# Weight buffers and their split, and the final layer norm moved between the Pool and Vector engines, in a two-layer graph-attention kernel

A Trainium2 kernel in raw Bass, reviewed for correctness before it was run.

## The reference

~~~python
import numpy as np
import jax
import jax.numpy as jnp
def _softmax(x, axis=-1):
    return jax.nn.softmax(x, axis=axis)
def _gelu(x):
    return jax.nn.gelu(x, approximate=True)
def _silu(x):
    return jax.nn.silu(x)
def _sigmoid(x):
    return jax.nn.sigmoid(x)
def _layernorm(x, axis=-1, eps=1e-05):
    m = jnp.mean(x, axis=axis, keepdims=True)
    v = jnp.var(x, axis=axis, keepdims=True)
    return (x - m) / jnp.sqrt(v + eps)
def _scatter_add(tgt, idx, src, axis=0):
    return tgt.at[idx].add(src)
def _segment_sum(src, seg, n):
    return jax.ops.segment_sum(src, seg, n)
kernel_name = 'mk_adj_resnorm_d1_adj_r2_e16536'
def setup_inputs(seed: int=0):
    np.random.seed(seed)
    _w = jnp.asarray
    def _rec_inputs():
        import jax
        import jax.numpy as jnp
        _gk = jax.random.key(seed)
        x = -0.0002928 + 1 * jax.random.normal(jax.random.fold_in(_gk, 1), (2048, 256), jnp.float32)
        _a = jax.random.bernoulli(jax.random.fold_in(_gk, 2), 0.00390625, (2048, 2048))
        _a = jnp.logical_or(_a, jnp.swapaxes(_a, -1, -2))
        _a = jnp.logical_or(_a, jnp.eye(2048, dtype=bool))
        _af = _a.astype(jnp.float32)
        adj = _af
        return (x, adj)
    x, adj = _rec_inputs()
    def _L0_gnn_setup():
        import jax, jax.numpy as jnp
        import numpy as np
        N = 4096
        D = 256
        L = 2
        NEG_SLOPE = 0.01
        def _gat_layer(x, W, adj):
            proj = x @ W
            Wh, Ws = jnp.split(proj, 2, axis=-1)
            scores = Wh @ Ws.T
            a = jax.nn.softmax(scores, axis=-1) * adj
            out = a @ Wh
            out = out + x
            return jax.nn.leaky_relu(out, NEG_SLOPE)
        key = jax.random.key(seed)
        k1, k2, k3 = jax.random.split(key, 3)
        inputs = jax.random.normal(k1, (N, D), dtype=jnp.float32)
        adj = jax.random.randint(k2, (N, N), 0, 2).astype(jnp.float32)
        W_stack = jax.random.normal(k3, (L, D, 2 * D), dtype=jnp.float32) * (1.0 / np.sqrt(D))
        return {'inputs': inputs, 'adj': adj, 'W_stack': W_stack}
    _L0_gnn_all = _L0_gnn_setup()
    _L0_gnn_in = {k: v for k, v in _L0_gnn_all.items() if k in ('W_stack',)}
    del _L0_gnn_all
    return {'x': x, 'adj': adj, 'L0_gnn_W_stack': _L0_gnn_in['W_stack']}
def reference(x, adj, L0_gnn_W_stack):
    import jax
    import jax.numpy as jnp
    def _L0_gnn_ref(inputs, adj, W_stack):
        import jax, jax.numpy as jnp
        import numpy as np
        N = 4096
        D = 256
        L = 2
        NEG_SLOPE = 0.01
        def _gat_layer(x, W, adj):
            proj = x @ W
            Wh, Ws = jnp.split(proj, 2, axis=-1)
            scores = Wh @ Ws.T
            a = jax.nn.softmax(scores, axis=-1) * adj
            out = a @ Wh
            out = out + x
            return jax.nn.leaky_relu(out, NEG_SLOPE)
        x = inputs
        for l in range(W_stack.shape[0]):
            x = _gat_layer(x, W_stack[l], adj)
        return x
    x = _layernorm(x + _L0_gnn_ref(x, adj, L0_gnn_W_stack), axis=-1)
    return x
_drawn_inputs = setup_inputs
def setup_inputs(seed=0):
    import zlib
    import numpy as np
    out = dict(_drawn_inputs(seed))
    spreads = {}
    factors = {}
    for name, (base, spread) in spreads.items():
        noise = np.random.default_rng([zlib.crc32(name.encode()), seed]).standard_normal(out[name].shape)
        drawn = base * np.exp(spread * noise) if base else spread * noise
        out[name] = jnp.asarray(drawn.astype(out[name].dtype))
    for name, factor in factors.items():
        out[name] = (out[name] * factor).astype(out[name].dtype)
    return out
~~~

## The kernel before

This version passed the check below.

~~~python
from contextlib import ExitStack
import concourse.bass as bass
from concourse import mybir
F32 = mybir.dt.float32
F32R = mybir.dt.float32r
ALU = mybir.AluOpType
ACT = mybir.ActivationFunctionType
AX_X = mybir.AxisListType.X
P = 128
BANK = 512
NEG_SLOPE = 0.01
EPS = 1e-05
def gat_resnorm_kernel(nc: bass.Bass, x: bass.AP, adj: bass.AP, W: bass.AP, out: bass.AP):
    N, D = x.shape
    L = W.shape[0]
    T = N // P
    K = D // P
    C = N // BANK
    Q = C
    JB = BANK // P
    TP_BANKS = 3
    BANK_OF_GROUP = [q % TP_BANKS for q in range(Q)]
    assert K == 2 and C == 4 and T % 2 == 0 and T >= 8 and 2 * D == BANK
    x_dram = x.rearrange("(t p) d -> t p d", p=P)
    adj_dram = adj.rearrange("(t p) n -> t p n", p=P)
    out_dram = out.rearrange("(t p) d -> t p d", p=P)
    w_dram = W.rearrange("l (k p) c -> l p k c", p=P)
    with ExitStack() as ctx:
        def sb(name, shape, dt=F32):
            return ctx.enter_context(nc.sbuf_tensor(name, shape, dt))
        def sem(name):
            return ctx.enter_context(nc.semaphore(name))
        scores = ctx.enter_context(nc.psum_tensor("scores", [P, C, BANK], F32))
        tp = ctx.enter_context(nc.psum_tensor("tp", [P, TP_BANKS, BANK], F32))
        pv = ctx.enter_context(nc.psum_tensor("pv", [P, BANK], F32))
        ident = sb("ident", [P, P])
        w_raw = sb("w_raw", [P, K, 2 * D])
        w_hi = sb("w_hi", [P, L, K, 2 * D], F32R)
        w_lo = sb("w_lo", [P, L, K, 2 * D], F32R)
        x_all = sb("x_all", [P, L, T, D])
        x_stage = sb("x_stage", [P, 2, D])
        xT_hi = sb("xT_hi", [P, 2, K, P], F32R)
        xT_lo = sb("xT_lo", [P, 2, K, P], F32R)
        proj = sb("proj", [P, 2, 2 * D])
        wh = sb("wh", [P, T, 2 * D], F32R)
        whT = sb("whT", [P, T, K, P])
        whT_hi = sb("whT_hi", [P, 2, K, P], F32R)
        whT_lo = sb("whT_lo", [P, 2, K, P], F32R)
        wsT_hi = sb("wsT_hi", [P, K, N], F32R)
        wsT_lo = sb("wsT_lo", [P, K, N], F32R)
        adj_sb = sb("adj_sb", [P, 2, N])
        probs = sb("probs", [P, 2, N])
        probsT_hi = sb("probsT_hi", [P, Q, BANK], F32R)
        probsT_lo = sb("probsT_lo", [P, Q, BANK], F32R)
        bank_max = sb("bank_max", [P, 2, C])
        neg_max = sb("neg_max", [P, 2])
        row_sum = sb("row_sum", [P, 2])
        inv_sum = sb("inv_sum", [P, 2])
        pv_lo = sb("pv_lo", [P, 2, D])
        pv_res = sb("pv_res", [P, 2, D])
        pv_sum = sb("pv_sum", [P, 2, D])
        x_last = sb("x_last", [P, 2, D])
        resid = sb("resid", [P, 2, D])
        stats = sb("stats", [P, 2, nc.vector.BN_STATS_DIM])
        mean_var = sb("mean_var", [P, 2, 2])
        var_eps = sb("var_eps", [P, 2])
        inv_std = sb("inv_std", [P, 2])
        minus_half = sb("minus_half", [P, 1])
        normed = sb("normed", [P, 2, D])
        w_loaded = sem("w_loaded")
        x_loaded = [sem("x_loaded0"), sem("x_loaded1")]
        adj_loaded = [sem("adj_loaded0"), sem("adj_loaded1")]
        out_stored = [sem("out_stored0"), sem("out_stored1")]
        consts_ready = sem("consts_ready")
        w_hi_ready = sem("w_hi_ready")
        w_split = sem("w_split")
        x_staged = sem("x_staged")
        xT_ready = sem("xT_ready")
        xT_hi_ready = sem("xT_hi_ready")
        xT_split = sem("xT_split")
        proj_ready = sem("proj_ready")
        proj_copied = sem("proj_copied")
        wh_hi_ready = sem("wh_hi_ready")
        wh_split = sem("wh_split")
        wT_ready = sem("wT_ready")
        wsT_hi_ready = sem("wsT_hi_ready")
        wT_split = sem("wT_split")
        whT_hi_ready = sem("whT_hi_ready")
        whT_split = sem("whT_split")
        scores_ready = sem("scores_ready")
        bank_max_ready = sem("bank_max_ready")
        neg_max_ready = sem("neg_max_ready")
        probs_ready = sem("probs_ready")
        inv_sum_ready = sem("inv_sum_ready")
        masked = sem("masked")
        probsT_ready = sem("probsT_ready")
        probsT_hi_ready = sem("probsT_hi_ready")
        probsT_split = sem("probsT_split")
        pv_ready = sem("pv_ready")
        pv_lo_ready = sem("pv_lo_ready")
        pv_res_ready = sem("pv_res_ready")
        pv_sum_ready = sem("pv_sum_ready")
        x_next_ready = sem("x_next_ready")
        resid_ready = sem("resid_ready")
        stats_ready = sem("stats_ready")
        mean_var_ready = sem("mean_var_ready")
        var_eps_ready = sem("var_eps_ready")
        inv_std_ready = sem("inv_std_ready")
        normed_ready = sem("normed_ready")
        block = ctx.enter_context(nc.Block())
        @block.sync
        def _(sp):
            def load_x(t, b):
                sp.dma_start(x_all[:, 0, t, :], x_dram[t]).then_inc(x_loaded[b], 16)
            def load_adj(t, b):
                sp.dma_start(adj_sb[:, b, :], adj_dram[t]).then_inc(adj_loaded[b], 16)
            def store_out(t, b):
                sp.wait_ge(normed_ready, t + 1)
                sp.dma_start(out_dram[t], normed[:, b, :]).then_inc(out_stored[b], 16)
            load_x(0, 0)
            load_x(1, 1)
            with sp.Fori(1, T // 2) as u:
                for b in range(2):
                    sp.wait_ge(x_staged, 2 * u + b - 1)
                    load_x(2 * u + b, b)
            load_adj(0, 0)
            load_adj(1, 1)
            with sp.Fori(1, T // 2) as u:
                for b in range(2):
                    sp.wait_ge(masked, C * (2 * u + b - 1))
                    load_adj(2 * u + b, b)
            for b in range(2):
                sp.wait_ge(masked, C * (T + b - 1))
                load_adj(b, b)
            for b in range(2):
                sp.wait_ge(masked, C * (T + b + 1))
                load_adj(2 + b, b)
            with sp.Fori(2, T // 2) as u:
                for b in range(2):
                    sp.wait_ge(masked, C * (T + 2 * u + b - 1))
                    load_adj(2 * u + b, b)
                    store_out(2 * u + b - 4, b)
            for t in range(T - 4, T):
                store_out(t, t % 2)
            for b in range(2):
                sp.wait_ge(out_stored[b], 16 * (T // 2))
        @block.gpsimd
        def _(pool):
            nc.gpsimd.memset(ident[:], 0.0).then_inc(consts_ready, 1)
            pool.wait_ge(consts_ready, 1)
            nc.gpsimd.affine_select(out=ident[:], in_=ident[:], compare_op=ALU.not_equal, fill=1.0,
                                    base=0, pattern=[[-1, P]], channel_multiplier=1).then_inc(consts_ready, 1)
            nc.gpsimd.memset(minus_half[:], -0.5).then_inc(consts_ready, 1)
            def stage_x(l, t, b, reuse):
                g = l * T + t
                if l == 0:
                    pool.wait_ge(x_loaded[b], 16 * ((t - b) // 2 + 1) if isinstance(t, int) else 8 * (t - b) + 16)
                else:
                    pool.wait_ge(x_next_ready, t + 1)
                if reuse:
                    pool.wait_ge(xT_ready, g - 1)
                nc.gpsimd.tensor_copy(x_stage[:, b, :], x_all[:, l, t, :]).then_inc(x_staged, 1)
            def add_x(l, t, b):
                g = l * T + t
                pool.wait_ge(pv_lo_ready, g + 1)
                nc.gpsimd.tensor_tensor(pv_res[:, b, :], pv_lo[:, b, :], x_all[:, l, t, :],
                                        ALU.add).then_inc(pv_res_ready, 1)
            def add_resid(t, b, reuse):
                pool.wait_ge(x_next_ready, T * (L - 1) + t + 1)
                if reuse:
                    pool.wait_ge(normed_ready, t - 1)
                nc.gpsimd.tensor_tensor(resid[:, b, :], x_last[:, b, :], x_all[:, 0, t, :],
                                        ALU.add).then_inc(resid_ready, 1)
            def normalise(t, b, reuse):
                pool.wait_ge(mean_var_ready, t + 1)
                nc.gpsimd.tensor_scalar(var_eps[:, b:b + 1], mean_var[:, b, 1:2], EPS, None,
                                        ALU.add).then_inc(var_eps_ready, 1)
                pool.wait_ge(var_eps_ready, t + 1)
                nc.gpsimd.tensor_tensor(inv_std[:, b:b + 1], var_eps[:, b:b + 1], minus_half[:],
                                        ALU.pow).then_inc(inv_std_ready, 1)
                pool.wait_ge(inv_std_ready, t + 1)
                if reuse:
                    pool.wait_ge(out_stored[b], 8 * (t - b))
                nc.gpsimd.tensor_scalar(normed[:, b, :], resid[:, b, :], mean_var[:, b, 0:1],
                                        inv_std[:, b:b + 1], ALU.subtract, ALU.mult).then_inc(normed_ready, 1)
            for l in range(L):
                last = l == L - 1
                stage_x(l, 0, 0, l > 0)
                stage_x(l, 1, 1, l > 0)
                with pool.Fori(1, T // 2) as u:
                    for b in range(2):
                        stage_x(l, 2 * u + b, b, True)
                if not last:
                    with pool.Fori(0, T // 2) as u:
                        for b in range(2):
                            add_x(l, 2 * u + b, b)
                else:
                    add_x(l, 0, 0)
                    add_resid(0, 0, False)
                    add_x(l, 1, 1)
                    add_resid(1, 1, False)
                    normalise(0, 0, False)
                    add_x(l, 2, 0)
                    add_resid(2, 0, True)
                    normalise(1, 1, False)
                    add_x(l, 3, 1)
                    add_resid(3, 1, True)
                    normalise(2, 0, True)
                    with pool.Fori(2, T // 2) as u:
                        for b in range(2):
                            add_x(l, 2 * u + b, b)
                            add_resid(2 * u + b, b, True)
                            normalise(2 * u + b - 1, 1 - b, True)
                    normalise(T - 1, 1, True)
        @block.scalar
        def _(act):
            for l in range(L):
                if l > 0:
                    act.wait_ge(w_split, l)
                act.dma_start(w_raw[:], w_dram[l]).then_inc(w_loaded, 16)
                if l == 0:
                    continue
            def proj_evac(l, t, b, reuse, tail):
                g = l * T + t
                act.wait_ge(proj_ready, g + 1)
                if reuse:
                    act.wait_ge(wT_ready, g - 1)
                    act.wait_ge(wh_split, g - 1)
                nc.scalar.copy(proj[:, b, :], scores[:, b, :]).then_inc(proj_copied, 1)
            def xT_evac(l, t, b, reuse):
                g = l * T + t
                act.wait_ge(xT_ready, g + 1)
                if reuse:
                    act.wait_ge(proj_ready, g - 1)
                nc.scalar.copy(xT_hi[:, b, :, :], tp[:, b, 0:D].rearrange("p (k i) -> p k i", k=K)
                               ).then_inc(xT_hi_ready, 1)
            def wT_evac(l, t, b):
                g = l * T + t
                act.wait_ge(wT_ready, g + 1)
                nc.scalar.copy(wsT_hi[:, :, bass.ts(t, P)],
                               scores[:, 2 + b, D:2 * D].rearrange("p (k i) -> p k i", k=K)
                               ).then_inc(wsT_hi_ready, 1)
            def scale_pv_lo(l, t, b):
                g = l * T + t
                act.wait_ge(pv_ready, g + 1)
                act.wait_ge(inv_sum_ready, g + 1)
                nc.scalar.activation(pv_lo[:, b, :], pv[:, D:2 * D], ACT.Copy,
                                     scale=inv_sum[:, b:b + 1]).then_inc(pv_lo_ready, 1)
            def probsT_round(l, t, q):
                act.wait_ge(probsT_ready, Q * (l * T + t) + q + 1)
                nc.scalar.copy(probsT_hi[:, q, :], tp[:, BANK_OF_GROUP[q], :]).then_inc(probsT_hi_ready, 1)
            def exponentials(l, t, b):
                g = l * T + t
                act.wait_ge(neg_max_ready, g + 1)
                nc.scalar.activation(probs[:, b, :], scores[:, :, :].rearrange("p c n -> p (c n)"), ACT.Exp,
                                     bias=neg_max[:, b:b + 1], accum_out=row_sum[:, b:b + 1]
                                     ).then_inc(probs_ready, 1)
            for l in range(L):
                again = l > 0
                xT_evac(l, 0, 0, again)
                xT_evac(l, 1, 1, again)
                proj_evac(l, 0, 0, again, False)
                xT_evac(l, 2, 0, True)
                proj_evac(l, 1, 1, again, False)
                wT_evac(l, 0, 0)
                with act.Fori(1, T // 2 - 1) as u:
                    for b in range(2):
                        xT_evac(l, 2 * u + b + 1, 1 - b, True)
                        proj_evac(l, 2 * u + b, b, True, False)
                        wT_evac(l, 2 * u + b - 1, 1 - b)
                xT_evac(l, T - 1, 1, True)
                proj_evac(l, T - 2, 0, True, False)
                wT_evac(l, T - 3, 1)
                proj_evac(l, T - 1, 1, True, False)
                wT_evac(l, T - 2, 0)
                wT_evac(l, T - 1, 1)
                exponentials(l, 0, 0)
                for q in range(Q):
                    probsT_round(l, 0, q)
                exponentials(l, 1, 1)
                with act.Fori(1, T // 2) as u:
                    for b in range(2):
                        s = 2 * u + b
                        scale_pv_lo(l, s - 2, b)
                        for q in range(Q):
                            probsT_round(l, s - 1, q)
                        exponentials(l, s, b)
                scale_pv_lo(l, T - 2, 0)
                for q in range(Q):
                    probsT_round(l, T - 1, q)
                scale_pv_lo(l, T - 1, 1)
        @block.vector
        def _(dve):
            def split_w(l):
                dve.wait_ge(w_loaded, 16 * (l + 1))
                nc.vector.tensor_copy(w_hi[:, l, :, :], w_raw[:]).then_inc(w_hi_ready, 1)
                dve.wait_ge(w_hi_ready, l + 1)
                nc.vector.tensor_tensor(w_lo[:, l, :, :], w_raw[:], w_hi[:, l, :, :].bitcast(F32),
                                        ALU.subtract).then_inc(w_split, 1)
            def xT_rest(l, t, b):
                g = l * T + t
                dve.wait_ge(xT_hi_ready, g + 1)
                nc.vector.tensor_tensor(xT_lo[:, b, :, :], tp[:, b, 0:D].rearrange("p (k i) -> p k i", k=K),
                                        xT_hi[:, b, :, :].bitcast(F32), ALU.subtract).then_inc(xT_split, 1)
            def split_wh(l, t, b):
                g = l * T + t
                dve.wait_ge(proj_copied, g + 1)
                nc.vector.tensor_copy(wh[:, t, 0:D], proj[:, b, 0:D]).then_inc(wh_hi_ready, 1)
                dve.wait_ge(wh_hi_ready, g + 1)
                nc.vector.tensor_tensor(wh[:, t, D:2 * D], proj[:, b, 0:D], wh[:, t, 0:D].bitcast(F32),
                                        ALU.subtract).then_inc(wh_split, 1)
            def wT_rest(l, t, b):
                g = l * T + t
                dve.wait_ge(wsT_hi_ready, g + 1)
                halves = scores[:, 2 + b, :].rearrange("p (h k i) -> p h k i", h=2, k=K)
                nc.vector.tensor_copy(whT[:, t, :, :], halves[:, 0])
                nc.vector.tensor_tensor(wsT_lo[:, :, bass.ts(t, P)], halves[:, 1],
                                        wsT_hi[:, :, bass.ts(t, P)].bitcast(F32),
                                        ALU.subtract).then_inc(wT_split, 1)
            def split_whT(l, t, b, reuse):
                g = l * T + t
                if reuse:
                    dve.wait_ge(scores_ready, C * (g - 1))
                nc.vector.tensor_copy(whT_hi[:, b, :, :], whT[:, t, :, :]).then_inc(whT_hi_ready, 1)
                dve.wait_ge(whT_hi_ready, g + 1)
                nc.vector.tensor_tensor(whT_lo[:, b, :, :], whT[:, t, :, :], whT_hi[:, b, :, :].bitcast(F32),
                                        ALU.subtract).then_inc(whT_split, 1)
            def maximum(l, t, b, c):
                dve.wait_ge(scores_ready, C * (l * T + t) + c + 1)
                nc.vector.tensor_reduce(bank_max[:, b, c:c + 1], scores[:, c, :], AX_X,
                                        ALU.max).then_inc(bank_max_ready, 1)
            def negate_max(l, t, b):
                dve.wait_ge(bank_max_ready, C * (l * T + t + 1))
                nc.vector.tensor_reduce(neg_max[:, b:b + 1], bank_max[:, b, :], AX_X, ALU.max,
                                        negate=True).then_inc(neg_max_ready, 1)
            def mask(l, t, b):
                g = l * T + t
                dve.wait_ge(probs_ready, g + 1)
                dve.wait_ge(adj_loaded[b], 8 * (g - b) + 16)
                for c in range(C):
                    cols = slice(c * BANK, (c + 1) * BANK)
                    nc.vector.tensor_tensor(probs[:, b, cols], probs[:, b, cols], adj_sb[:, b, cols],
                                            ALU.mult).then_inc(masked, 1)
                nc.vector.reciprocal(inv_sum[:, b:b + 1], row_sum[:, b:b + 1]).then_inc(inv_sum_ready, 1)
            def probsT_rest(l, t, q):
                dve.wait_ge(probsT_hi_ready, Q * (l * T + t) + q + 1)
                nc.vector.tensor_tensor(probsT_lo[:, q, :], tp[:, BANK_OF_GROUP[q], :],
                                        probsT_hi[:, q, :].bitcast(F32), ALU.subtract
                                        ).then_inc(probsT_split, 1)
            def epilogue(l, t, b, reuse):
                g = l * T + t
                dve.wait_ge(pv_res_ready, g + 1)
                nc.vector.scalar_tensor_tensor(out=pv_sum[:, b, :], in0=pv[:, 0:D], scalar=inv_sum[:, b:b + 1],
                                               in1=pv_res[:, b, :], op0=ALU.mult, op1=ALU.add
                                               ).then_inc(pv_sum_ready, 1)
                dve.wait_ge(pv_sum_ready, g + 1)
                if l < L - 1:
                    dst = x_all[:, l + 1, t, :]
                else:
                    dst = x_last[:, b, :]
                    if reuse:
                        dve.wait_ge(resid_ready, t - 1)
                nc.vector.scalar_tensor_tensor(out=dst, in0=pv_sum[:, b, :], scalar=NEG_SLOPE,
                                               in1=pv_sum[:, b, :], op0=ALU.mult, op1=ALU.max
                                               ).then_inc(x_next_ready, 1)
            def statistics(t, b):
                dve.wait_ge(resid_ready, t + 1)
                nc.vector.bn_stats(stats[:, b, :], resid[:, b, :]).then_inc(stats_ready, 1)
                dve.wait_ge(stats_ready, t + 1)
                nc.vector.bn_aggr(mean_var[:, b, :], stats[:, b, :]).then_inc(mean_var_ready, 1)
            def step(l, s, b, scoring=True, finish=True, norm=True, split=True, reuse=True):
                mask(l, s - 1, 1 - b)
                if finish:
                    epilogue(l, s - 2, b, reuse)
                if split:
                    split_whT(l, s + 1, 1 - b, True)
                if scoring:
                    for c in range(C - 1):
                        maximum(l, s, b, c)
                probsT_rest(l, s - 1, 0)
                probsT_rest(l, s - 1, 1)
                if scoring:
                    maximum(l, s, b, C - 1)
                    negate_max(l, s, b)
                if norm and l == L - 1:
                    statistics(s - 2, b)
                for q in range(2, Q):
                    probsT_rest(l, s - 1, q)
            split_w(0)
            for l in range(L):
                xT_rest(l, 0, 0)
                if l == 0:
                    for later in range(1, L):
                        split_w(later)
                xT_rest(l, 1, 1)
                split_wh(l, 0, 0)
                xT_rest(l, 2, 0)
                split_wh(l, 1, 1)
                wT_rest(l, 0, 0)
                with dve.Fori(1, T // 2 - 1) as u:
                    for b in range(2):
                        xT_rest(l, 2 * u + b + 1, 1 - b)
                        split_wh(l, 2 * u + b, b)
                        wT_rest(l, 2 * u + b - 1, 1 - b)
                xT_rest(l, T - 1, 1)
                split_wh(l, T - 2, 0)
                wT_rest(l, T - 3, 1)
                split_whT(l, 0, 0, l > 0)
                split_whT(l, 1, 1, l > 0)
                split_wh(l, T - 1, 1)
                wT_rest(l, T - 2, 0)
                wT_rest(l, T - 1, 1)
                for c in range(C):
                    maximum(l, 0, 0, c)
                negate_max(l, 0, 0)
                step(l, 1, 1, finish=False, norm=False)
                step(l, 2, 0, reuse=False)
                step(l, 3, 1, reuse=False)
                with dve.Fori(2, T // 2 - 1) as u:
                    for b in range(2):
                        step(l, 2 * u + b, b)
                step(l, T - 2, 0)
                step(l, T - 1, 1, split=False)
                step(l, T, 0, scoring=False, split=False)
                epilogue(l, T - 1, 1, True)
                if l == L - 1:
                    statistics(T - 1, 1)
        @block.tensor
        def _(pe):
            def transpose_x(l, t, b, reuse):
                g = l * T + t
                pe.wait_ge(x_staged, g + 1)
                if reuse:
                    pe.wait_ge(xT_split, g - 1)
                for k in range(K):
                    mm = nc.tensor.transpose(tp[:, b, k * P:(k + 1) * P], x_stage[:, b, k * P:(k + 1) * P],
                                             ident[:])
                mm.then_inc(xT_ready, 1)
            def project(l, t, b, reuse):
                g = l * T + t
                pe.wait_ge(xT_split, g + 1)
                if reuse:
                    pe.wait_ge(proj_copied, g - 1)
                for k in range(K):
                    nc.tensor.matmul(scores[:, b, :], xT_hi[:, b, k, :], w_hi[:, l, k, :],
                                     start=(k == 0), stop=False)
                    nc.tensor.matmul(scores[:, b, :], xT_hi[:, b, k, :], w_lo[:, l, k, :],
                                     start=False, stop=False)
                    mm = nc.tensor.matmul(scores[:, b, :], xT_lo[:, b, k, :], w_hi[:, l, k, :],
                                          start=False, stop=(k == K - 1))
                mm.then_inc(proj_ready, 1)
            def transpose_w(l, t, b, reuse):
                g = l * T + t
                pe.wait_ge(proj_copied, g + 1)
                if reuse:
                    pe.wait_ge(wT_split, g - 1)
                for h in range(2 * K):
                    mm = nc.tensor.transpose(scores[:, 2 + b, h * P:(h + 1) * P],
                                             proj[:, b, h * P:(h + 1) * P], ident[:])
                mm.then_inc(wT_ready, 1)
            def score(l, t, b, c):
                for k in range(K):
                    cols = slice(c * BANK, (c + 1) * BANK)
                    nc.tensor.matmul(scores[:, c, :], whT_hi[:, b, k, :], wsT_hi[:, k, cols],
                                     start=(k == 0), stop=False)
                    nc.tensor.matmul(scores[:, c, :], whT_hi[:, b, k, :], wsT_lo[:, k, cols],
                                     start=False, stop=False)
                    mm = nc.tensor.matmul(scores[:, c, :], whT_lo[:, b, k, :], wsT_hi[:, k, cols],
                                          start=False, stop=(k == K - 1))
                mm.then_inc(scores_ready, 1)
            def transpose_probs(l, t, b, q):
                g = l * T + t
                pe.wait_ge(masked, C * g + q + 1)
                bank = BANK_OF_GROUP[q]
                if q >= TP_BANKS:
                    pe.wait_ge(probsT_split, Q * g + q - TP_BANKS + 1)
                elif not (isinstance(t, int) and g == 0):
                    held = max(r for r in range(Q) if BANK_OF_GROUP[r] == bank)
                    pe.wait_ge(probsT_split, Q * (g - 1) + held + 1)
                for j in range(JB):
                    lhs = probs[:, b, (q * JB + j) * P:(q * JB + j + 1) * P]
                    mm = nc.tensor.transpose(tp[:, bank, j * P:(j + 1) * P], lhs, ident[:])
                mm.then_inc(probsT_ready, 1)
            def weigh(l, t, q):
                g = l * T + t
                pe.wait_ge(probsT_split, Q * g + q + 1)
                if q == 0 and not (isinstance(t, int) and g == 0):
                    pe.wait_ge(pv_sum_ready, g)
                for j in range(JB):
                    first, final = q == 0 and j == 0, q == Q - 1 and j == JB - 1
                    rows = q * JB + j
                    hi, lo = (a[:, q, j * P:(j + 1) * P] for a in (probsT_hi, probsT_lo))
                    def with_lo():
                        nc.tensor.matmul(pv[:, 0:D], lo, wh[:, rows, 0:D], start=False, stop=False)
                    if final:
                        with_lo()
                    mm = nc.tensor.matmul(pv[:, :], hi, wh[:, rows, :], start=first, stop=final)
                    if not final:
                        with_lo()
                if q == Q - 1:
                    mm.then_inc(pv_ready, 1)
            def step(l, s, b):
                g = l * T + s
                pe.wait_ge(whT_split, g + 1)
                pe.wait_ge(probs_ready, g)
                for c in range(C - 1):
                    score(l, s, b, c)
                transpose_probs(l, s - 1, 1 - b, 0)
                transpose_probs(l, s - 1, 1 - b, 1)
                score(l, s, b, C - 1)
                value_rest(l, s - 1, 1 - b)
            def value_rest(l, t, b):
                transpose_probs(l, t, b, 2)
                weigh(l, t, 0)
                transpose_probs(l, t, b, 3)
                for q in range(1, Q):
                    weigh(l, t, q)
            pe.wait_ge(consts_ready, 2)
            for l in range(L):
                again = l > 0
                transpose_x(l, 0, 0, again)
                transpose_x(l, 1, 1, again)
                pe.wait_ge(w_split, l + 1)
                project(l, 0, 0, again)
                transpose_x(l, 2, 0, True)
                project(l, 1, 1, again)
                transpose_w(l, 0, 0, again)
                with pe.Fori(1, T // 2 - 1) as u:
                    for b in range(2):
                        transpose_x(l, 2 * u + b + 1, 1 - b, True)
                        project(l, 2 * u + b, b, True)
                        transpose_w(l, 2 * u + b - 1, 1 - b, True)
                transpose_x(l, T - 1, 1, True)
                project(l, T - 2, 0, True)
                transpose_w(l, T - 3, 1, True)
                project(l, T - 1, 1, True)
                transpose_w(l, T - 2, 0, True)
                transpose_w(l, T - 1, 1, True)
                pe.wait_ge(whT_split, l * T + 1)
                pe.wait_ge(wh_split, (l + 1) * T)
                pe.wait_ge(wT_split, (l + 1) * T)
                for c in range(C):
                    score(l, 0, 0, c)
                step(l, 1, 1)
                with pe.Fori(1, T // 2) as u:
                    for b in range(2):
                        step(l, 2 * u + b, b)
                transpose_probs(l, T - 1, 1, 0)
                transpose_probs(l, T - 1, 1, 1)
                value_rest(l, T - 1, 1)
_INS = ['x', 'adj', 'L0_gnn_W_stack']
_OUTS = [((2048, 256), 'float32')]
def kernel(**inputs):
    import numpy as _np
    import concourse.bacc as _bacc
    from concourse import mybir as _mybir
    from concourse.bass_utils import run_bass_kernel_spmd as _run
    nc = _bacc.Bacc("TRN2", target_bir_lowering=False, num_devices=1)
    arrays, args = {}, []
    for name in _INS:
        a = _np.ascontiguousarray(inputs[name])
        arrays[f"in_{name}_dram"] = a
        args.append(nc.dram_tensor(f"in_{name}_dram", a.shape, _mybir.dt.from_np(a.dtype), kind="ExternalInput").ap())
    for i, (shape, dtype) in enumerate(_OUTS):
        dt = _mybir.dt.from_np(_np.dtype(dtype))
        args.append(nc.dram_tensor(f"out_{i}_dram", shape, dt, kind="ExternalOutput").ap())
    gat_resnorm_kernel(nc, *args)
    r = _run(nc, [arrays], core_ids=[0])
    got = tuple(r.results[0][f"out_{i}_dram"] for i in range(len(_OUTS)))
    return got[0]
~~~

## The change

The raw weights of both layers now load at once into separate halves of `w_raw`, each with its own semaphore. `w_hi` and `w_lo` hold one layer at a time and are refilled after the earlier layer's projections, which saves SBUF and takes the second split off the start of the kernel. In the layer norm, Pool keeps only the small inverse standard deviation (variance plus an `eps` tile, then a power). The full-width subtract and multiply runs on the Vector engine one step later, and `bn_aggr` is set behind a `probsT_rest`.

~~~diff
--- before.py
+++ after.py
@@ -33,11 +33,11 @@
         scores = ctx.enter_context(nc.psum_tensor("scores", [P, C, BANK], F32))
         tp = ctx.enter_context(nc.psum_tensor("tp", [P, TP_BANKS, BANK], F32))
         pv = ctx.enter_context(nc.psum_tensor("pv", [P, BANK], F32))
         ident = sb("ident", [P, P])
-        w_raw = sb("w_raw", [P, K, 2 * D])
-        w_hi = sb("w_hi", [P, L, K, 2 * D], F32R)
-        w_lo = sb("w_lo", [P, L, K, 2 * D], F32R)
+        w_raw = sb("w_raw", [P, L, K, 2 * D])
+        w_hi = sb("w_hi", [P, K, 2 * D], F32R)
+        w_lo = sb("w_lo", [P, K, 2 * D], F32R)
         x_all = sb("x_all", [P, L, T, D])
         x_stage = sb("x_stage", [P, 2, D])
         xT_hi = sb("xT_hi", [P, 2, K, P], F32R)
         xT_lo = sb("xT_lo", [P, 2, K, P], F32R)
@@ -65,10 +65,11 @@
         mean_var = sb("mean_var", [P, 2, 2])
         var_eps = sb("var_eps", [P, 2])
         inv_std = sb("inv_std", [P, 2])
         minus_half = sb("minus_half", [P, 1])
+        eps = sb("eps", [P, 1])
         normed = sb("normed", [P, 2, D])
-        w_loaded = sem("w_loaded")
+        w_loaded = [sem(f"w_loaded{l}") for l in range(L)]
         x_loaded = [sem("x_loaded0"), sem("x_loaded1")]
         adj_loaded = [sem("adj_loaded0"), sem("adj_loaded1")]
         out_stored = [sem("out_stored0"), sem("out_stored1")]
         consts_ready = sem("consts_ready")
@@ -150,8 +151,10 @@
             pool.wait_ge(consts_ready, 1)
             nc.gpsimd.affine_select(out=ident[:], in_=ident[:], compare_op=ALU.not_equal, fill=1.0,
                                     base=0, pattern=[[-1, P]], channel_multiplier=1).then_inc(consts_ready, 1)
             nc.gpsimd.memset(minus_half[:], -0.5).then_inc(consts_ready, 1)
+            nc.gpsimd.memset(eps[:], EPS).then_inc(consts_ready, 1)
+            pool.wait_ge(consts_ready, 4)
             def stage_x(l, t, b, reuse):
                 g = l * T + t
                 if l == 0:
                     pool.wait_ge(x_loaded[b], 16 * ((t - b) // 2 + 1) if isinstance(t, int) else 8 * (t - b) + 16)
@@ -170,20 +173,15 @@
                 if reuse:
                     pool.wait_ge(normed_ready, t - 1)
                 nc.gpsimd.tensor_tensor(resid[:, b, :], x_last[:, b, :], x_all[:, 0, t, :],
                                         ALU.add).then_inc(resid_ready, 1)
-            def normalise(t, b, reuse):
+            def inverse_std(t, b):
                 pool.wait_ge(mean_var_ready, t + 1)
-                nc.gpsimd.tensor_scalar(var_eps[:, b:b + 1], mean_var[:, b, 1:2], EPS, None,
+                nc.gpsimd.tensor_tensor(var_eps[:, b:b + 1], mean_var[:, b, 1:2], eps[:],
                                         ALU.add).then_inc(var_eps_ready, 1)
                 pool.wait_ge(var_eps_ready, t + 1)
                 nc.gpsimd.tensor_tensor(inv_std[:, b:b + 1], var_eps[:, b:b + 1], minus_half[:],
                                         ALU.pow).then_inc(inv_std_ready, 1)
-                pool.wait_ge(inv_std_ready, t + 1)
-                if reuse:
-                    pool.wait_ge(out_stored[b], 8 * (t - b))
-                nc.gpsimd.tensor_scalar(normed[:, b, :], resid[:, b, :], mean_var[:, b, 0:1],
-                                        inv_std[:, b:b + 1], ALU.subtract, ALU.mult).then_inc(normed_ready, 1)
             for l in range(L):
                 last = l == L - 1
                 stage_x(l, 0, 0, l > 0)
                 stage_x(l, 1, 1, l > 0)
@@ -194,34 +192,24 @@
                     with pool.Fori(0, T // 2) as u:
                         for b in range(2):
                             add_x(l, 2 * u + b, b)
                 else:
-                    add_x(l, 0, 0)
-                    add_resid(0, 0, False)
-                    add_x(l, 1, 1)
-                    add_resid(1, 1, False)
-                    normalise(0, 0, False)
-                    add_x(l, 2, 0)
-                    add_resid(2, 0, True)
-                    normalise(1, 1, False)
-                    add_x(l, 3, 1)
-                    add_resid(3, 1, True)
-                    normalise(2, 0, True)
+                    for t in range(4):
+                        add_x(l, t, t % 2)
+                        if t:
+                            inverse_std(t - 1, 1 - t % 2)
+                        add_resid(t, t % 2, t >= 2)
                     with pool.Fori(2, T // 2) as u:
                         for b in range(2):
                             add_x(l, 2 * u + b, b)
+                            inverse_std(2 * u + b - 1, 1 - b)
                             add_resid(2 * u + b, b, True)
-                            normalise(2 * u + b - 1, 1 - b, True)
-                    normalise(T - 1, 1, True)
+                    inverse_std(T - 1, 1)
         @block.scalar
         def _(act):
             for l in range(L):
-                if l > 0:
-                    act.wait_ge(w_split, l)
-                act.dma_start(w_raw[:], w_dram[l]).then_inc(w_loaded, 16)
-                if l == 0:
-                    continue
-            def proj_evac(l, t, b, reuse, tail):
+                act.dma_start(w_raw[:, l, :, :], w_dram[l]).then_inc(w_loaded[l], 16)
+            def proj_evac(l, t, b, reuse):
                 g = l * T + t
                 act.wait_ge(proj_ready, g + 1)
                 if reuse:
                     act.wait_ge(wT_ready, g - 1)
@@ -258,21 +246,21 @@
             for l in range(L):
                 again = l > 0
                 xT_evac(l, 0, 0, again)
                 xT_evac(l, 1, 1, again)
-                proj_evac(l, 0, 0, again, False)
+                proj_evac(l, 0, 0, again)
                 xT_evac(l, 2, 0, True)
-                proj_evac(l, 1, 1, again, False)
+                proj_evac(l, 1, 1, again)
                 wT_evac(l, 0, 0)
                 with act.Fori(1, T // 2 - 1) as u:
                     for b in range(2):
                         xT_evac(l, 2 * u + b + 1, 1 - b, True)
-                        proj_evac(l, 2 * u + b, b, True, False)
+                        proj_evac(l, 2 * u + b, b, True)
                         wT_evac(l, 2 * u + b - 1, 1 - b)
                 xT_evac(l, T - 1, 1, True)
-                proj_evac(l, T - 2, 0, True, False)
+                proj_evac(l, T - 2, 0, True)
                 wT_evac(l, T - 3, 1)
-                proj_evac(l, T - 1, 1, True, False)
+                proj_evac(l, T - 1, 1, True)
                 wT_evac(l, T - 2, 0)
                 wT_evac(l, T - 1, 1)
                 exponentials(l, 0, 0)
                 for q in range(Q):
@@ -291,12 +279,14 @@
                 scale_pv_lo(l, T - 1, 1)
         @block.vector
         def _(dve):
             def split_w(l):
-                dve.wait_ge(w_loaded, 16 * (l + 1))
-                nc.vector.tensor_copy(w_hi[:, l, :, :], w_raw[:]).then_inc(w_hi_ready, 1)
+                dve.wait_ge(w_loaded[l], 16)
+                if l > 0:
+                    dve.wait_ge(proj_ready, l * T)
+                nc.vector.tensor_copy(w_hi[:], w_raw[:, l, :, :]).then_inc(w_hi_ready, 1)
                 dve.wait_ge(w_hi_ready, l + 1)
-                nc.vector.tensor_tensor(w_lo[:, l, :, :], w_raw[:], w_hi[:, l, :, :].bitcast(F32),
+                nc.vector.tensor_tensor(w_lo[:], w_raw[:, l, :, :], w_hi[:].bitcast(F32),
                                         ALU.subtract).then_inc(w_split, 1)
             def xT_rest(l, t, b):
                 g = l * T + t
                 dve.wait_ge(xT_hi_ready, g + 1)
@@ -365,14 +355,23 @@
                                                ).then_inc(x_next_ready, 1)
             def statistics(t, b):
                 dve.wait_ge(resid_ready, t + 1)
                 nc.vector.bn_stats(stats[:, b, :], resid[:, b, :]).then_inc(stats_ready, 1)
-                dve.wait_ge(stats_ready, t + 1)
+            def aggregate(b):
                 nc.vector.bn_aggr(mean_var[:, b, :], stats[:, b, :]).then_inc(mean_var_ready, 1)
-            def step(l, s, b, scoring=True, finish=True, norm=True, split=True, reuse=True):
+            def normalise(t, b, reuse):
+                if reuse:
+                    dve.wait_ge(out_stored[b], 8 * (t - b))
+                dve.wait_ge(inv_std_ready, t + 1)
+                nc.vector.tensor_scalar(normed[:, b, :], resid[:, b, :], mean_var[:, b, 0:1],
+                                        inv_std[:, b:b + 1], ALU.subtract, ALU.mult).then_inc(normed_ready, 1)
+            def step(l, s, b, scoring=True, finish=True, split=True):
+                first = isinstance(s, int)
                 mask(l, s - 1, 1 - b)
+                if l == L - 1 and not (first and s < 3):
+                    normalise(s - 3, 1 - b, not (first and s < 5))
                 if finish:
-                    epilogue(l, s - 2, b, reuse)
+                    epilogue(l, s - 2, b, not (first and s < 4))
                 if split:
                     split_whT(l, s + 1, 1 - b, True)
                 if scoring:
                     for c in range(C - 1):
@@ -381,18 +380,19 @@
                 probsT_rest(l, s - 1, 1)
                 if scoring:
                     maximum(l, s, b, C - 1)
                     negate_max(l, s, b)
-                if norm and l == L - 1:
+                if l == L - 1 and finish:
                     statistics(s - 2, b)
-                for q in range(2, Q):
-                    probsT_rest(l, s - 1, q)
+                    dve.wait_ge(stats_ready, s - 1)
+                    probsT_rest(l, s - 1, 2)
+                    aggregate(b)
+                else:
+                    probsT_rest(l, s - 1, 2)
+                probsT_rest(l, s - 1, 3)
             split_w(0)
             for l in range(L):
                 xT_rest(l, 0, 0)
-                if l == 0:
-                    for later in range(1, L):
-                        split_w(later)
                 xT_rest(l, 1, 1)
                 split_wh(l, 0, 0)
                 xT_rest(l, 2, 0)
                 split_wh(l, 1, 1)
@@ -409,23 +409,30 @@
                 split_whT(l, 1, 1, l > 0)
                 split_wh(l, T - 1, 1)
                 wT_rest(l, T - 2, 0)
                 wT_rest(l, T - 1, 1)
+                if l < L - 1:
+                    split_w(l + 1)
                 for c in range(C):
                     maximum(l, 0, 0, c)
                 negate_max(l, 0, 0)
-                step(l, 1, 1, finish=False, norm=False)
-                step(l, 2, 0, reuse=False)
-                step(l, 3, 1, reuse=False)
-                with dve.Fori(2, T // 2 - 1) as u:
+                step(l, 1, 1, finish=False)
+                for t in range(2, 6):
+                    step(l, t, t % 2)
+                with dve.Fori(3, T // 2 - 1) as u:
                     for b in range(2):
                         step(l, 2 * u + b, b)
                 step(l, T - 2, 0)
                 step(l, T - 1, 1, split=False)
                 step(l, T, 0, scoring=False, split=False)
+                if l == L - 1:
+                    normalise(T - 2, 0, True)
                 epilogue(l, T - 1, 1, True)
                 if l == L - 1:
                     statistics(T - 1, 1)
+                    dve.wait_ge(stats_ready, T)
+                    aggregate(1)
+                    normalise(T - 1, 1, True)
         @block.tensor
         def _(pe):
             def transpose_x(l, t, b, reuse):
                 g = l * T + t
@@ -441,13 +448,13 @@
                 pe.wait_ge(xT_split, g + 1)
                 if reuse:
                     pe.wait_ge(proj_copied, g - 1)
                 for k in range(K):
-                    nc.tensor.matmul(scores[:, b, :], xT_hi[:, b, k, :], w_hi[:, l, k, :],
+                    nc.tensor.matmul(scores[:, b, :], xT_hi[:, b, k, :], w_hi[:, k, :],
                                      start=(k == 0), stop=False)
-                    nc.tensor.matmul(scores[:, b, :], xT_hi[:, b, k, :], w_lo[:, l, k, :],
+                    nc.tensor.matmul(scores[:, b, :], xT_hi[:, b, k, :], w_lo[:, k, :],
                                      start=False, stop=False)
-                    mm = nc.tensor.matmul(scores[:, b, :], xT_lo[:, b, k, :], w_hi[:, l, k, :],
+                    mm = nc.tensor.matmul(scores[:, b, :], xT_lo[:, b, k, :], w_hi[:, k, :],
                                           start=False, stop=(k == K - 1))
                 mm.then_inc(proj_ready, 1)
             def transpose_w(l, t, b, reuse):
                 g = l * T + t
~~~

## The check

The check is the build for the chip, then a run in the instruction-level simulator with its race detector on. The run must end, and the outputs must be finite and agree with the reference within bounds. The ways it can end:

A. it passes
B. a data race: two accesses to the same memory (SBUF, PSUM or DRAM) that nothing orders, a PSUM bank conflict among them
C. a semaphore race: a wait that different increments can meet, or an increment or clear that is not ordered with a wait and can change what the wait sees
D. deadlock or hang: instructions wait on each other for ever, whether the build finds the cycle, the simulator stops, or the run times out
E. NaN or inf turns up in an output or on the way
F. wrong values: finite, but they differ from the reference by more than the check allows
G. a read of memory that was never written or still holds another tile's data, or an access out of bounds
H. the build refuses the kernel: no space, an operand or instruction that the hardware rules do not allow, or a check of the builder such as low-precision accumulation
I. the chip stops the program with an error

## The review, before the run

The constants are T=16, C=Q=4, L=2.

**Weights.** `w_hi` and `w_lo` are now overwritten between layers.
- The readers on PE are the layer 0 `project` calls, which raise `proj_ready` 16 times, each on the last matmul. `split_w(1)` runs `dve.wait_ge(proj_ready, l * T)`, which is 16, so every read is over.
- Layer 1 projections wait for `w_split >= 2`, and the increment follows both writes.
- `w_raw` halves are disjoint, with one DMA per `w_loaded[l]`, so no partial counts mix. The removed ACT wait protected the old shared `w_raw` and the count of the old shared `w_loaded`.
- The space falls from 20 to 16 KiB per partition.

**Constants.** `consts_ready` reaches 4 from one queue. PE still waits for 2, as before. Pool now waits for 4 before using `eps` and `minus_half`.

**Counts in layer 1.**
- `step` runs s=1, 2..5, 6..13 (loop), 14, 15, 16.
- `normalise(s-3)` for s=3..16 gives t=0..13. The explicit calls add 14 and 15, 16 in all.
- `statistics`/`aggregate(s-2)` gives 0..14, then 15.
- `inverse_std` gives 0..2, then 3..14 in the loop, then 15.
- `dve.wait_ge(stats_ready, s - 1)` is t+1 for t=s-2.
- Parities hold: s-3 has parity `1 - b`.

**Buffers reused in the norm.**
- `mean_var` read by `normalise(t)`: `inv_std_ready >= t+1` comes from a Pool power that waited for `mean_var_ready >= t+1`, so this same-engine read is ordered.
- `mean_var` overwritten by `aggregate(t)`: DVE has already run `normalise(t-1)`, which waited for `inv_std_ready >= t`, so Pool's read for t-2 is over. `normalise(t-2)` is ordered through `normed_ready`, `add_resid(t)` and `resid_ready`.
- `var_eps` and `inv_std`: Pool lost its own `inv_std_ready` wait. Before `inverse_std(t)`, however, Pool ran `add_resid(t)`, which waited for `normed_ready >= t-1`. That follows `normalise(t-2)` and therefore the power at t-2.
- `resid`: the same `normed_ready >= t-1` protects both DVE readers.
- `stats`: `bn_aggr(t)` waits for its `bn_stats`. The later overwrite follows the mean_var/inv_std round trip.
- `normed`: `out_stored[b] >= 8*(t-b)` is 16 per earlier store of that parity. At t=2 it is 16, at t=14 it is 112. Only one store per semaphore is in flight.
- `x_last`: `not (first and s < 4)` starts the `resid_ready` wait at t=2, as needed.

**Deadlock, the place of least trust.** DVE step s now blocks in `normalise(s-3)`.
- It needs Pool's `inverse_std(s-3)`, which queues behind `add_x(s-2)`.
- `add_x(s-2)` needs ACT's `scale_pv_lo(s-2)`, and so PE's `value_rest(s-2)`.
- That in turn needs `probsT_rest(s-2, 3)`, `epilogue(s-3)` and `mask(s-2)`, all in DVE step s-1.
- `aggregate(s-3)` is also in step s-1. Earlier Pool work needs nothing from DVE later than `x_next_ready` from step s-1; its `normed_ready` is from step s-2. Nothing points back into step s.

SP: `store_out(t-2)` follows `load_adj(t+2)`, which needs `mask(t)` in step t+1. `normalise(t)` in step t+3 waits for that store, so the store can already proceed. `mask(m)` needs `load_adj(m)`, queued behind `store_out(m-5)`, whose normalise ran in step m-2.

Tail: `normalise(14)` needs `add_x(15)`, hence `probsT_rest(15, 3)` in step 16, already issued. `inverse_std(15)` follows `aggregate(15)`. The chain closes.

**PSUM.** The moved work touches only SBUF. `probsT_rest` keeps its order 0 to 3, so the bank handshakes on `tp`, `pv` and `scores` are unchanged.

**Build.** All `proj_evac` and `step` call sites match the new signatures. `isinstance(s, int)` short-circuits comparisons on loop values. The `tensor_scalar` uses two fp32 [P,1] scalars, and its operands all start at partition 0. The extra wait expressions in the DVE loop are a small unknown.

**Numerics.** The formula is the same in fp32: variance plus 1e-5, power -0.5, subtract and multiply. The hi/lo split of W is unchanged.

A 92%, B 2.5%, C 1%, D 2%, E 0.3%, F 0.7%, G 0.3%, H 1%, I 0.2%.

Forecast: A.

## The result

The version passed the check.

## An earlier try

An earlier version of this change deadlocked:

~~~text
DeadlockException: Deadlock detected!
simulate(): machine quiescent with 22 timeline(s) still parked — deadlock:
  core 0 I-1517: parked on SemWait { wait: SyncWait { sync_type: semaphore, id: 142, ant_name: Some("inv_std_ready"), wait_mode: sem_ge_imm, wait_value: Some(1), wait_reg: None }, receive_overhead_ns: 7 }
  core 0 I-1519: parked on DeviceAcquire { device: Engine { engine: DVE, component: WAIT_STAGE }, role: OTHER, parts: DeviceParts { mask: 65535, mode: 0 } }
  core 0 I-1521: parked on DeviceAcquire { device: Engine { engine: DVE, component: WAIT_STAGE }, role: OTHER, parts: DeviceParts { mask: 65535, mode: 0 } }
  core 0 I-1523: parked on DeviceAcquire { device: Engine { engine: DVE, component: WAIT_STAGE }, role: OTHER, parts: DeviceParts { mask: 65535, mode: 0 } }
  core 0 I-1525: parked on DeviceAcquire { device: Engine { engine: DVE, component: WAIT_STAGE }, role: OTHER, parts: DeviceParts { mask: 65535, mode: 0 } }
  core 0 I-1527: parked on DeviceAcquire { device: Engine { engine: DVE, component: WAIT_STAGE }, role: OTHER, parts: DeviceParts { mask: 65535, mode: 0 } }
[cut]
~~~

From that version to this one:

~~~diff
--- before.py
+++ after.py
@@ -195,14 +195,14 @@
                 else:
                     for t in range(4):
                         add_x(l, t, t % 2)
-                        add_resid(t, t % 2, t >= 2)
                         if t:
                             inverse_std(t - 1, 1 - t % 2)
+                        add_resid(t, t % 2, t >= 2)
                     with pool.Fori(2, T // 2) as u:
                         for b in range(2):
                             add_x(l, 2 * u + b, b)
+                            inverse_std(2 * u + b - 1, 1 - b)
                             add_resid(2 * u + b, b, True)
-                            inverse_std(2 * u + b - 1, 1 - b)
                     inverse_std(T - 1, 1)
         @block.scalar
         def _(act):
~~~

## Why

**Order on Pool, the deciding place.** In layer 1, DVE `step(3)` runs `mask(2)`, then `normalise(0)`, then `epilogue(1)`. `normalise(0)` waits for `inv_std_ready >= 1`. `epilogue(1)` raises `x_next_ready` to 18, and it stands behind that wait.

In the earlier try, Pool ran `add_x(1)`, `add_resid(1)`, `inverse_std(0)`. `add_resid(1)` waits for `x_next_ready` at `T * (L - 1) + t + 1`, which is 18. So DVE waited in `normalise(0)` for `inverse_std(0)`. That was queued behind `add_resid(1)`, which waited for `epilogue(1)`, queued behind `normalise(0)`. The tool text fits: `inv_std_ready` with `wait_value: Some(1)`, a value that only `normalise(0)` waits for, and other timelines parked on the DVE's `WAIT_STAGE`.

The passing version moves only `inverse_std(t-1)` ahead of `add_resid(t)`, in the unrolled part and in the loop. `inverse_std(0)` now needs two things:
- `aggregate(0)`, in DVE step 2.
- `add_x(1)`, through `scale_pv_lo(1)` and `pv_ready`. That needs `probsT_rest(1, 3)`, `epilogue(0)` and `mask(1)`, all in DVE step 2.

The general form is that `normalise(s-3)` needs only step s-1 and earlier. At the end, `normalise(14)` stands ahead of `epilogue(15)`, and `inverse_std(14)` stands ahead of `add_resid(15)`, so the same order saves the tail.

**Small norm buffers.** Pool no longer waits for its own `inv_std_ready`. Before `inverse_std(t)` it has passed the `normed_ready >= t - 1` wait of `add_resid(t)`. That implies `normalise(t-2)` is done, and so is the power that fed it. `var_eps` and `inv_std` may then be rewritten, and so may `resid`. Dropping that `normed_ready` wait would leave `inv_std` and `resid` to the order of the DVE's own instructions (not run).

`aggregate(t)` rewrites `mean_var` after `normalise(t-1)`, so Pool has finished reading t-2. The VectorE page of the Trainium skill says that program order alone does not make a read after a write safe on that engine. `dve.wait_ge(stats_ready, s - 1)` supplies the order for `bn_aggr`, with s - 1 equal to t + 1 for t = s - 2.

**Stores.** `normalise(t)` with reuse waits for `out_stored[b] >= 8 * (t - b)`: 16 at t = 2, 112 at t = 14. Up to t = 13, the store of t - 2 is queued behind `load_adj(t+2)`, which needs `mask(t)` from step t + 1, and `normalise(t)` comes in step t + 3. At t = 14 and 15 that store stands behind `load_adj(15)`, which needs `mask(13)` from step 14, and both `normalise` calls come after step 16. So the store can always proceed.

**Weights.** `split_w(1)` overwrites `w_hi` and `w_lo` after `dve.wait_ge(proj_ready, l * T)`, that is 16, when every layer 0 projection is done. At this place the wait is also implied by `split_wh(T-1)`, which waited for `proj_copied >= 16`. At its old place, after `xT_rest(0)`, the same wait would hang: the second projection needs `xT_rest(1)`, which would stand behind it (not run). Layer 1 projections wait for `w_split >= 2`. The two loads fill separate halves of `w_raw` on separate semaphores.

**What stays open.** The log of the earlier try is cut, so Pool's own parked line is not seen; that half of the cycle comes from the code. No run leaves out any of the other waits, so their necessity is reasoned only. No timing is shown.

## On a chip

The simulator pass gives no result from a chip, and nothing shown tells how the Pool power or the `Exp` table behave there against the check's bounds; the page "ScalarE: Activation LUTs" of the Trainium skill reports up to 165 ULP for a measured `exp`. The moved `tensor_scalar` may enter a two-port mode that blocks Pool for its length (the skill's SBUF page), which would change timing, while the order rests on semaphores in the code.

## The review in hindsight

The forecast was right. The step that decided it is the deadlock paragraph, which the review itself called the place of least trust. It followed `normalise(s-3)` back through `inverse_std(s-3)`, `add_x(s-2)` and the value path, and found everything in step s-1 or earlier. It also closed the tail through `add_x(15)` and the store path through SP.

One link was left implicit. "Nothing points back into step s" holds only because `add_resid(s-2)`, which waits for `epilogue(s-2)` in step s, stands after `inverse_std(s-3)` on Pool. The deadlock paragraph did not name that call or quote the order of the three Pool lines. The earlier try differs in exactly that order and hung. Had the review been reading that version, the same list of predecessors would have needed `add_resid(s-2)` in it.

The buffer and count checks hold when recounted, among them the use of `normed_ready >= t-1` to replace the removed Pool wait.

## What to carry to other kernels

When work moves from one in-order engine to another, list for each new wait everything queued ahead of its producer, and check that none of it needs something queued behind the wait. Here two adjacent Pool calls in the other order gave a deadlock, with all counts unchanged. When a wait is removed along with the moved work, find the remaining wait that still covers the reuse of each buffer, and count it at the first reuse and at the last.
